# A change to a kernel

A Trainium2 kernel in raw Bass. Each change is traced through the code before it is run; then its result is given, and at the end why.

## The inputs

From the reference program:

~~~python
kernel_name = 'mk_cond_seq_d1_seqx_r4_3995c1'
~~~

The reference program's inputs, by name, type and shape:

~~~text
x: float32 [8, 512, 256]
cond_2048: float32 [8, 512]
mask_BxS_ff1: float32 [8, 512]
L0_cond_norm_w: float32 [256]
L0_cond_norm_b: float32 [256]
L0_cond_q_w: float32 [256, 256]
L0_cond_q_b: float32 [256]
L0_cond_k_w: float32 [256, 256]
L0_cond_k_b: float32 [256]
L0_cond_v_w: float32 [256, 256]
L0_cond_v_b: float32 [256]
L0_cond_emb_w: float32 [512, 512]
L0_cond_emb_b: float32 [512]
L0_cond_sb_norm_w: float32 [256]
L0_cond_sb_norm_b: float32 [256]
L0_cond_out_w: float32 [256, 256]
L0_cond_out_b: float32 [256]
~~~

## The kernel

This version passes the check below. Parts that the changes do not touch are left out, as marked.

~~~python
from contextlib import ExitStack
import concourse.bass as bass
from concourse import mybir
F32 = mybir.dt.float32
BF16 = mybir.dt.bfloat16
ALU = mybir.AluOpType
ACT = mybir.ActivationFunctionType
AXIS_X = mybir.AxisListType.X
P = 128
B, T, D = 8, 512, 256
HEADS = 16
HD = D // HEADS
TE = 512
EPS = 1e-5
MASKED = 1000000.0
CH = T // P
KD = D // P
KE = TE // P
GH = 4
NG = HEADS // GH
GC = GH * HD
STEPS = NG * CH
UNITS = STEPS * GH
MAX_LEAD = 6
PAIRS = GH // 2
P_SLOTS = 4
ST_BANKS = 2
# ... lines 28 to 30 left out
ROWS_PROD = 3 * HD
# ... lines 32 to 34 left out
VW = 32
# ... lines 36 to 42 left out
A, Z, AZ = (0,), (1,), (0, 1)
JOBS = {
    0: ("proj", 3, 0, Z), 1: ("outp", 1, -2, A), 2: ("outp", 1, -2, Z),
    3: ("proj", 0, 1, A), 4: ("proj", 0, 1, Z), 5: ("vproj", 0, 1, A), 6: ("vproj", 0, 1, Z),
    7: ("proj", 1, 1, A), 8: ("proj", 1, 1, Z), 9: ("vproj", 1, 1, A), 10: ("vproj", 1, 1, Z),
    11: ("proj", 2, 1, A), 12: ("proj", 2, 1, Z), 13: ("outp", 0, -1, A), 14: ("outp", 0, -1, Z),
    15: ("proj", 3, 1, A),
}
FIRST_JOBS = {1: ("xturn", 0, 1, AZ), 2: ("xturn", 1, 1, AZ), 3: ("proj", 0, 1, AZ), 5: ("vproj", 0, 1, AZ),
              6: ("proj", 1, 1, AZ), 7: ("vproj", 1, 1, AZ), 8: ("proj", 2, 1, AZ), 15: ("proj", 3, 1, A)}
SIDE = {0: ("xturn", 0, 1), 1: ("yturn", 3, -1), 2: ("xturn", 1, 1), 5: ("yturn", 0, 0), 7: ("hturn", 0, -1),
        9: ("yturn", 1, 0), 10: ("hturn", 1, -1), 13: ("yturn", 2, 0)}
LAST_JOBS = {0: ("proj", 3, 0, Z), 1: ("outp", 1, -2, A), 2: ("outp", 1, -2, Z)}
LAST_SIDE = {1: ("yturn", 3, -1), 5: ("yturn", 0, 0), 6: ("hturn", 0, -1), 7: ("hturn", 1, -1),
             9: ("yturn", 1, 0), 13: ("yturn", 2, 0)}
# ... lines 58 to 64 left out
LATE = {(2, 1): ("proj", 3, 0), (6, 1): ("proj", 0, 1), (11, 1): ("hturn", 0, -1), (10, 1): ("proj", 1, 1),
        (12, 0): ("hturn", 1, -1), (14, 1): ("proj", 2, 1)}
LATE_FIRST = {(11, 0): ("proj", 1, 1), (14, 1): ("proj", 2, 1)}
X_STAT = {(11, 0): (0,), (11, 2): (1,), (12, 2): (2,), (13, 1): (3,), (15, 0): (4,)}
Y_STAT = {(2, 2): (0,), (3, 0): (1,), (3, 2): (2,), (4, 0): (3, 4)}
X_STAT_FIRST = 5
TURN_STEP = 8
EMBEDDING = {(0, 13): 0, (0, 14): 1, (1, 1): 2, (1, 2): 3}
EMBEDDING_LOADS = (0, 1, 2, 3, 5, 6, 7, 9, 10)
WARM_FIRST = {2: 5, 8: 4}
# ... lines 75 to 81 stand in the diff
    kind, i, db = table[step][0:3]
    return (kind, i, b + db) + table[step][3:]
def of_loop(b, first, middle, last):
    return first if isinstance(b, int) and b == -1 else last if isinstance(b, int) and b == B - 1 else middle
def wide(b, t):
    return isinstance(b, int) and b == B - 1 and t >= WIDE_STEP
def short(b, t):
    return isinstance(b, int) and b == B - 1 and t >= SHORT_STEP
def job_at(b, step):
    if step < 0:
        b, step = b - 1, step + STEPS
    return work_at(of_loop(b, FIRST_JOBS, JOBS, LAST_JOBS), b, step)
def side_at(b, step):
    if step < 0:
        b, step = b - 1, step + STEPS
    return work_at(of_loop(b, {}, SIDE, LAST_SIDE), b, step)
# ... lines 98 to 104 left out
def exists(batch):
    return not isinstance(batch, int) or 0 <= batch < B
def job_exists(kind, b, db):
    if isinstance(b, int) and b == B and kind in ("hturn", "outp"):
        return False
    return exists(b + db)
def wait(engine, semaphore, count):
    if not isinstance(count, int) or count > 0:
        engine.wait_ge(semaphore, count)
def wait_apart(engine, met, semaphore, count):
    if not isinstance(count, int):
        engine.wait_ge(met, 1)
    wait(engine, semaphore, count)
def attention_layer(nc, x, cond, mask, norm_w, norm_b, q_w, q_b, k_w, k_b, v_w, v_b,
                    emb_w, emb_b, sb_w, sb_b, out_w, out_b, out):
    with ExitStack() as ctx:
# ... lines 121 to 124 left out
        def sem(name):
            return ctx.enter_context(nc.semaphore(name))
        w_qk = sb("w_qk", [P, KD, NG, 2 * GC])
        w_v = sb("w_v", [P, KD, D])
        w_o = sb("w_o", [P, KD, D])
        w_e = sb("w_e", [P, KE, 2 * D])
# ... lines 131 to 136 left out
        vb_row = sb("vb_row", [P, D])
        ob_row = sb("ob_row", [P, D])
        ident = sb("ident", [P, P])
        exponent = sb("exponent", [P, CH])
# ... lines 141 to 156 left out
        x_in = sb("x_in", [P, CH, D])
        spacer = sb("spacer", [P, 1])
# ... lines 159 to 163 left out
        x_norm = sb("x_norm", [P, CH, D])
# ... lines 165 to 168 left out
        q_rows = sb("q_rows", [P, NG, GH, T], BF16)
        k_rows = sb("k_rows", [P, NG, GH, T], BF16)
        negmax = sb("negmax", [P, 2, GH * CH])
        max_parts = sb("max_parts", [GH * CH, 2, 2, P], BF16)
        v_plain = sb("v_plain", [P, CH, D])
        v_biased = sb("v_biased", [P, CH, GC])
        v_rows = sb("v_rows", [P, CH, HEADS, VW])
        probs = sb("probs", [P, P_SLOTS, GH, T])
        y_t = sb("y_t", [P, T])
        y_recip = sb("y_recip", [P, CH, GH])
        y = sb("y", [P, CH, D])
        y_stats = sb("y_stats", [P, CH, 6])
        y_mv = sb("y_mv", [P, CH, 2])
        y_last_stats = sb("y_last_stats", [P, CH, 2, 6])
        y_negmean = sb("y_negmean", [P, CH])
        y_vareps = sb("y_vareps", [P, CH])
        y_rstd = sb("y_rstd", [P, CH])
        y_norm = sb("y_norm", [P, CH, D])
        h_tanh = sb("h_tanh", [P, KD, T])
        h_lin = sb("h_lin", [P, KD, T])
        h_t = sb("h_t", [P, KD, T])
        last_warm = sb("last_warm", [P, 1])
        x_res = sb("x_res", [P, CH, D])
        out_sb = sb("out_sb", [P, CH, D])
        st_ps = [psum(f"st_ps{i}", [P, T]) for i in range(ST_BANKS)]
        mx_ps = [psum(f"mx_ps{i}", [P, 2, T]) for i in range(PAIRS)]
        pv_ps = psum("pv_ps", [P, T])
        job_ps = psum("job_ps", [P, T])
        qk_dram = nc.dram_tensor("qk_dram", (NG, COPIES, HD, 2 * GH, T), BF16, kind="Internal").ap()
# ... lines 198 to 218 left out
        mask_col_ready = sem("mask_col_ready")
        silu_ready = sem("silu_ready")
        cond_turned = sem("cond_turned")
        cond_ready = sem("cond_ready")
        emb_ready = sem("emb_ready")
        emb_loaded = sem("emb_loaded")
        maskp_ready = sem("maskp_ready")
        setup_chain = sem("setup_chain")
        pool_chain = sem("pool_chain")
# ... lines 228 to 233 stand in the diff
        last_out = sem("last_out")
        max_ready = sem("max_ready")
        st_ready = sem("st_ready")
        pv_done = sem("pv_done")
        turned = {k: sem(f"{k}_done") for k in ("proj", "yturn", "cturn", "xturn", "hturn", "outp", "vproj")}
        max_done = sem("max_done")
        exp_done = sem("exp_done")
        full_ready = sem("full_ready")
        part0_ready = sem("part0_ready")
# ... lines 243 to 251 left out
        recip_ready = sem("recip_ready")
        y_ready = sem("y_ready")
        x_bn = sem("x_bn")
        y_bn = sem("y_bn")
# ... lines 256 to 258 left out
        y_stat_ready = sem("y_stat_ready")
        y_rstd_ready = sem("y_rstd_ready")
# ... lines 261 to 266 left out
        h_ready = sem("h_ready")
# ... lines 268 to 273 left out
        def emptied(kind, i, batch):
            if kind == "proj":
                return full_ready, NG * batch + i + 1
            if kind == "yturn":
                return y_ready, NG * batch + i + 1
            of = {"xturn": xt_ready, "vproj": v_plain_ready, "hturn": h_lin_ready, "outp": out_ready}[kind]
            return of, 2 * batch + i + 1
        first_ps = {("xturn", 0): job_ps[:, :], ("xturn", 1): mx_ps[0][:, 0, :], ("proj", 0): mx_ps[0][:, 1, :],
                    ("vproj", 0): mx_ps[1][:, 0, :], ("proj", 1): mx_ps[1][:, 1, :], ("vproj", 1): job_ps[:, :],
                    ("proj", 2): st_ps[0][:, :], ("proj", 3): job_ps[:, :]}
        def job_bank(kind, i, b):
            return first_ps[kind, i] if isinstance(b, int) and b == -1 else job_ps[:, :]
        def side_bank(b, t):
            return job_ps[:, :] if short(b, t) else mx_ps[0][:, 0, :]
        def bank_freed(t, b):
            if isinstance(b, int) and b == -1:
# ... lines 290 to 292 left out
            for back in range(t - 1, t - STEPS, -1):
                if isinstance(b, int) and b == 0 and back < 0:
# ... lines 295 to 306 left out
        last_ps = [[mx_ps[i][:, k, :] for k in range(KD)] for i in range(2)]
        last_out_ps = [st_ps[0], pv_ps, job_ps, st_ps[1]]
        late_out_ps = [job_ps, st_ps[1]]
        wide_ps = [st_ps[0][:, :], st_ps[1][:, :], mx_ps[1][:, 0, :], mx_ps[1][:, 1, :]]
        def st_bank(b, t, h):
            return wide_ps[h] if wide(b, t) else st_ps[h % ST_BANKS][:, :]
        def in_prologue(batch, i):
            return isinstance(batch, int) and batch == 0 and i < NG - 1
        def last_body(b):
            return isinstance(b, int) and b == B
        def copies(i, side, own, rest):
            heads = slice(side * GH + PAIRS * own, side * GH + PAIRS * (own + 1))
            of = qk_dram[i, rest:rest + PARTS, :, heads, :].rearrange("s l h t -> l s (h t)")
            return of if side == 0 else of[:, ::-1]
        def fill_rows(engine, i, half, own):
            at = HALF * half + PARTS
            heads = slice(PAIRS * own, PAIRS * (own + 1))
            filled = own_filled[i] if half == own else rest_filled[i]
            for side, rows in enumerate((q_rows, k_rows)):
                engine.dma_start(rows[at:at + ROWS_PROD, i, heads, :].rearrange("p h t -> p (h t)"),
                                 copies(i, side, own, half != own)).then_inc(filled, 16)
        def fill_halves(engine, i, halves, n):
            engine.wait_ge(copies_saved, 16 * PARTS * (n + 1))
            for half in halves:
                fill_rows(engine, i, half, half)
            engine.wait_ge(rest_saved, 16 * (n + 1))
            for half in halves:
                fill_rows(engine, i, half, 1 - half)
        def max_row(g, part):
            return q_rows[ROW_MAX + part:ROW_MAX + part + 1, g, :, :].rearrange("p h (c t) -> p (h c) t", t=P)
        block = ctx.enter_context(nc.Block())
        @block.tensor
        def _(pe):
            def keep_warm(ps, count):
                for _ in range(count):
                    pe.matmul(ps[:, :], warm_in[:, 0:P], warm_in[:, :], start=True, stop=True)
            pe.wait_ge(warm_ready, 1)
            keep_warm(pv_ps, 8)
            pe.wait_ge(consts_ready, 1)
            pe.wait_ge(mask_loaded, 16)
            for c in range(CH):
                mm = pe.transpose(st_ps[0][:, c * B:(c + 1) * B], mask_in[:, c * P:(c + 1) * P], ident[0:B, 0:B])
            mm.then_inc(mask_turned, 1)
            keep_warm(pv_ps, WARM_MASK)
            def turn_cond():
                pe.wait_ge(silu_ready, 1)
                for k in range(KE):
                    mm = pe.transpose(st_ps[1][:, k * B:(k + 1) * B], cond_silu[:, k * P:(k + 1) * P], ident[0:B, 0:B])
                mm.then_inc(cond_turned, 1)
            def embedding(m):
# ... lines 357 to 362 left out
                for k in range(KE):
                    mm = pe.matmul(job_ps[:, m * B:(m + 1) * B], w_e[:, k, m * P:(m + 1) * P], cond_t[:, k, :],
                                   start=(k == 0), stop=(k == KE - 1))
                mm.then_inc(emb_ready, 1)
            def max_quad(b, t):
                ahead = t + MAX_LEAD
                mb, step = (b, ahead) if ahead < STEPS else (b + 1, ahead - STEPS)
# ... lines 370 to 374 left out
                first = isinstance(mb, int) and mb == 0
                for j in range(PAIRS):
                    if first and step == 0:
# ... lines 378 to 383 left out
                    wait(pe, max_done, PAIRS * (STEPS * mb + step - 1) + j + 1)
                    if j == 0 and side_at(b, t - 1) and not short(b, t - 1):
                        wait(pe, *emptied(*side_at(b, t - 1)))
# ... lines 387 to 389 left out
                    for half in range(2):
                        base, h = HALF * half, PAIRS * half + j
                        pe.matmul(mx_ps[j][:, half, :], q_rows[base:base + ROWS_MX, g, h, c * P:(c + 1) * P],
                                  k_rows[base:base + ROWS_MX, g, h, :], start=True, stop=True,
                                  tile_position=(base, 0)).then_inc(max_ready, 1)
                    if first:
                        keep_warm(pv_ps, WARM_MAX.get((step, j), 0))
            def max_turn(b, t):
# ... lines 398 to 400 left out
                pe.wait_ge(max_done, PAIRS * CH * (NG * d + i + 1))
                pe.transpose(mx_ps[1][0:GH * CH, 0, 0:P], negmax[:, i % 2, :], ident[:, :]).then_inc(turned["cturn"], 1)
            def st_unit(b, t, h):
# ... lines 404 to 406 left out
                if c == 0 and h == 0:
                    pe.wait_ge(rest_filled[g], REST_DMAS * 16 * (b + 1))
                    pe.wait_ge(max_filled[g], 2 * 16 * (b + 1))
                    if isinstance(b, int) and b == 0 and g == 0:
                        pe.wait_ge(cond_ready, 1)
                        pe.wait_ge(part0_ready, NG - 1)
                u = GH * t + h
                if wide(b, t) and t > WIDE_STEP:
                    pe.wait_ge(exp_done, UNITS * b + u - GH + 1)
                elif wide(b, t) and h >= ST_BANKS:
                    pe.wait_ge(max_done, PAIRS * STEPS * B)
# ... lines 418 to 422 left out
            def pv_step(b, t):
                b, t = (b, t - 1) if t else (b - 1, STEPS - 1)
                if not exists(b):
                    return
                g, c = t // CH, t % CH
                if c == 0:
                    pe.wait_ge(v_ready, NG * b + g + 1)
                    wait(pe, yt_ready, NG * b + g)
                pe.wait_ge(exp_done, UNITS * b + GH * (t + 1))
                for h in range(GH):
# ... lines 433 to 451 stand in the diff
                        for c in range(2):
                            mm = pe.transpose(last_ps[half][k][:, c * P:(c + 1) * P],
                                              y_norm[:, 2 * half + c, k * P:(k + 1) * P], ident[:, :])
                        mm.then_inc(last_turned, 1)
                for half in range(2):
                    if half == 1:
                        pe.wait_ge(out_ready, 2 * (B - 1))
                    for k in range(KD):
                        pe.wait_ge(last_h, KD * half + k + 1)
                        for c in range(2):
                            tok = (2 * half + c) * P
                            mm = pe.matmul(last_out_ps[2 * half + c][:, 0:D], h_t[:, k, tok:tok + P], w_o[:, k, :],
                                           start=(k == 0), stop=(k == KD - 1))
                            if k == KD - 1:
                                mm.then_inc(last_chunk, 1)
            def turn_x(ps, i, d):
                pe.wait_ge(x_norm_ready, CH * (d + 1))
                for c in range(CH):
                    mm = pe.transpose(ps[:, c * P:(c + 1) * P], x_norm[:, c, i * P:(i + 1) * P], ident[:, :])
                return mm
            def job(t, b):
                if not job_at(b, t):
                    return
                kind, i, d, halves = job_at(b, t)
# ... lines 476 to 478 left out
                if isinstance(b, int) and (b, t - 1) in EMBEDDING:
                    pe.wait_ge(setup_chain, 6 + EMBEDDING[b, t - 1] + 1)
                if kind == "proj":
                    if isinstance(d, int) and d == 0 and i == 0:
                        pe.wait_ge(qk_loaded, QK_DMAS * 16)
                    pe.wait_ge(xt_ready, KD * (d + 1))
                    for k in halves:
                        mm = pe.matmul(ps, w_qk[:, k, i, :], x_norm_t[:, k, :], start=(k == 0), stop=(k == KD - 1))
                elif kind == "vproj":
                    if isinstance(d, int) and d == 0:
                        pe.wait_ge(v_loaded, V_DMAS * 16)
                    pe.wait_ge(xt_ready, KD * (d + 1))
                    for c in halves:
                        tok = (2 * i + c) * P
                        for k in range(KD):
                            mm = pe.matmul(ps[:, c * D:(c + 1) * D], x_norm_t[:, k, tok:tok + P], w_v[:, k, :],
                                           start=(k == 0), stop=(k == KD - 1))
                elif kind == "xturn":
                    turn_x(ps, i, d).then_inc(turned["xturn"], 1)
                    return
                else:
                    pe.wait_ge(h_ready, KD * (d + 1))
                    for c in halves:
                        tok = (2 * i + c) * P
                        for k in range(KD):
                            mm = pe.matmul(ps[:, c * D:(c + 1) * D], h_t[:, k, tok:tok + P], w_o[:, k, :],
                                           start=(k == 0), stop=(k == KD - 1))
                if 1 in halves:
                    mm.then_inc(turned[kind], 1)
            def side(t, b):
                if not side_at(b, t):
                    return
                kind, i, d = side_at(b, t)
                ps = side_bank(b, t)
                if isinstance(b, int):
                    for back in range(t - 1, t - STEPS, -1):
                        if side_at(b, back):
                            wait(pe, *emptied(*side_at(b, back)))
# ... lines 517 to 520 left out
                mb, step = (b, ahead) if ahead < STEPS else (b + 1, ahead - STEPS)
                if not exists(mb):
                    mb, step = B - 1, STEPS - 1
                if not short(b, t):
                    pe.wait_ge(max_done, PAIRS * (STEPS * mb + step) + 1)
                if kind == "yturn":
                    pe.wait_ge(yt_ready, NG * d + i + 1)
                    for c in range(CH):
                        mm = pe.transpose(ps[:, c * P:(c + 1) * P], y_t[:, c * P:(c + 1) * P], ident[:, :])
                elif kind == "xturn":
                    mm = turn_x(ps, i, d)
                else:
                    pe.wait_ge(y_norm_ready, CH * (d + 1))
                    for c in range(CH):
                        mm = pe.transpose(ps[:, c * P:(c + 1) * P], y_norm[:, c, i * P:(i + 1) * P], ident[:, :])
                mm.then_inc(turned[kind], 1)
            def body(b):
                for t in range(STEPS):
# ... lines 539 to 544 left out
                        st_unit(b, t, 3)
                    pv_step(b, t)
                    if not short(b, t):
                        max_quad(b, t)
                    if not wide(b, t):
                        st_unit(b, t, 2)
                        st_unit(b, t, 3)
                    if short(b, t):
                        max_turn(b, t)
                        max_quad(b, t)
# ... lines 555 to 566 stand in the diff
                        keep_warm(pv_ps, WARM_FIRST[t])
                if last_body(b):
                    last_rows()
            run(pe, body)
        @block.scalar
        def _(act):
            act.wait_ge(cond_loaded, 16)
            act.activation(cond_tanh[:, :], cond_in[:, :], ACT.Tanh, scale=0.5).then_inc(tanh_ready, 1)
            act.wait_ge(norm_loaded, 2 * 16)
            def exp_unit(b, t, h):
                if not exists(b):
                    return
                u = GH * t + h
                if h == 0:
                    wait(act, pv_done, STEPS * b + t - P_SLOTS + 1)
                act.wait_ge(st_ready, UNITS * b + u + 1)
                act.activation(probs[:, t % P_SLOTS, h, :], st_bank(b, t, h), ACT.Exp).then_inc(exp_done, 1)
            def read_job(b, t, half):
# ... lines 585 to 588 left out
                if kind == "proj" and half == 1:
# ... lines 590 to 596 left out
                elif half == 1:
                    return
                elif kind == "proj":
                    act.wait_ge(turned["proj"], NG * d + i + 1)
# ... lines 601 to 604 left out
                elif kind == "vproj":
                    act.wait_ge(turned["vproj"], 2 * d + i + 1)
                    wait(act, v_biased_ready, NG * d)
                    act.copy(v_plain[:, 2 * i:2 * i + 2, :], ps.rearrange("p (c f) -> p c f", f=D)
                             ).then_inc(v_plain_ready, 1)
            def read_xturn(ps, i, d):
                act.wait_ge(turned["xturn"], KD * d + i + 1)
                wait(act, turned["proj"], NG * d)
                act.activation(x_norm_t[:, i, :], ps, ACT.Identity, bias=nb_col[:, i:i + 1],
                               scale=nw_col[:, i:i + 1]).then_inc(xt_ready, 1)
            def read_side(b, t):
                if not side_at(b, t):
                    return
                kind, i, d = side_at(b, t)
                if kind == "xturn":
                    read_xturn(mx_ps[0][:, 0, :], i, d)
                elif kind == "hturn":
                    act.wait_ge(turned["hturn"], KD * d + i + 1)
                    act.wait_ge(mod_ready, d + 1)
                    wait(act, h_ready, KD * d)
                    act.activation(h_lin[:, i, :], side_bank(b, t), ACT.Identity, bias=mod_now[:, 1, i:i + 1],
                                   scale=mod_now[:, 0, i:i + 1]).then_inc(h_lin_ready, 1)
            def tanh_of_h(b, t):
                of = of_loop(b, {}, TANH, LAST_TANH)
                if t not in of or not side_at(b, of[t]):
                    return
                _, i, d = side_at(b, of[t])
# ... lines 632 to 641 left out
            def load_embedding(n):
                with nc.allow_non_contiguous_dma(reason="small vectors, once"):
                    loads = [(w_e[:, k, :], emb_w[k * P:(k + 1) * P, :]) for k in range(KE)]
                    loads += [(sbw_col[:, :], sb_w.rearrange("(k p) -> p k", p=P)),
                              (sbb_col[:, :], sb_b.rearrange("(k p) -> p k", p=P)),
                              (eb_col[:, :], emb_b.rearrange("(k p) -> p k", p=P)),
                              (ob_row[:, :], out_b.rearrange("(a n) -> a n", a=1).broadcast_to((P, D))),
                              (w_o[:, :, :], out_w.rearrange("(k p) n -> p k n", p=P))]
                    assert len(loads) == len(EMBEDDING_LOADS) == EMB_DMAS
                    dst, src = loads[n]
                    act.dma_start(dst, src).then_inc(emb_loaded, 16)
            def yt_copy(b, t):
                n = t // CH - 1
                b, g = (b, n) if n >= 0 else (b - 1, NG - 1)
                if not exists(b):
# ... lines 657 to 662 stand in the diff
                    exp_unit(b, t, 0)
                    exp_unit(b, t, 1)
                    read_job(b, t - 1, 1)
                    tanh_of_h(b, t)
                    if t % CH == 0:
                        yt_copy(b, t)
                    if isinstance(b, int) and b == 0 and t in EMBEDDING_LOADS:
                        load_embedding(EMBEDDING_LOADS.index(t))
                    exp_unit(b, t, 2)
# ... lines 672 to 674 left out
                if isinstance(b, int) and b == -1:
                    place_first_max()
                if last_body(b):
                    last_rows()
            def last_rows():
                act.activation(last_warm[:, :], eb_col[:, 0:1], ACT.Silu)
                act.wait_ge(turned["outp"], 2 * (B - 1))
                for half in range(2):
                    at = half * 2 * P
                    for k in range(KD):
                        act.wait_ge(last_turned, KD * half + k + 1)
                        act.activation(h_t[:, k, at:at + 2 * P], last_ps[half][k][:, 0:2 * P], ACT.Silu,
# ... lines 687 to 691 left out
        def _(dve):
            dve.memset(warm_in[:, :].bitcast(F32), 0.0).then_inc(warm_ready, 1)
            dve.memset(k_rows[0:HALF + P // 4, 0:NG // 2, :, :].bitcast(F32), TWO_ONES).then_inc(k_preset, 1)
            def mask_rows():
                dve.wait_ge(mask_loaded, 16)
                dve.tensor_scalar(mask_bias[:, :], mask_in[:, :], -1.0, MASKED, ALU.add, ALU.mult).then_inc(setup_chain, 1)
# ... lines 698 to 708 left out
                dve.tensor_copy(mask_col[:, :, :], st_ps[0][:, 0:CH * B].rearrange("p (c b) -> p c b", b=B)
                                ).then_inc(mask_col_ready, 1)
            def silu_of_cond():
                dve.wait_ge(tanh_ready, 1)
                dve.scalar_tensor_tensor(cond_tanh[:, :], cond_tanh[:, :], 1.0, cond_in[:, :], ALU.add, ALU.mult
                                         ).then_inc(setup_chain, 1)
                dve.wait_ge(setup_chain, 6)
                dve.tensor_scalar(cond_silu[:, :], cond_tanh[:, :], 0.5, None, ALU.mult).then_inc(silu_ready, 1)
# ... lines 717 to 723 left out
            def read_embedding(half):
                dve.wait_ge(emb_ready, KD * (half + 1))
                for m in range(KD * half, KD * (half + 1)):
                    dve.tensor_scalar(emb_t[:, m, :], job_ps[:, m * B:(m + 1) * B], eb_col[:, m:m + 1],
                                      1.0 if m < KD else 0.0, ALU.add, ALU.add).then_inc(setup_chain, 1)
            def mix_embedding():
                dve.wait_ge(setup_chain, 6 + 2 * KD)
                for k in range(KD):
                    dve.tensor_scalar(mod_full[:, 0, k, :], emb_t[:, k, :], sbw_col[:, k:k + 1], None, ALU.mult)
                    dve.scalar_tensor_tensor(mod_full[:, 1, k, :], emb_t[:, k, :], sbb_col[:, k:k + 1], emb_t[:, KD + k, :],
                                             ALU.mult, ALU.add).then_inc(setup_chain, 1)
                dve.wait_ge(setup_chain, 6 + 3 * KD)
                dve.tensor_scalar(mod_half[:, :, :, :], mod_full[:, :, :, :], 0.5, None, ALU.mult).then_inc(setup_done, 1)
            def max_pair(b, t, j):
                ahead = t + MAX_LEAD
                mb, step = (b, ahead) if ahead < STEPS else (b + 1, ahead - STEPS)
# ... lines 740 to 742 left out
                if c == 0 and j == 0:
                    wait(dve, turned["cturn"], NG * mb + g - 1)
                dve.wait_ge(max_ready, 2 * (PAIRS * (STEPS * mb + step) + j + 1))
                by_pair = negmax[:, g % 2, :].rearrange("p (a j c) -> p a j c", a=2, c=CH)
                dve.tensor_reduce(by_pair[:, :, j, c], mx_ps[j][:, :, :], AXIS_X, ALU.max, negate=True).then_inc(max_done, 1)
            def stats(src, raw, c, ready):
                dve.bn_stats(raw[:, c, :], src[:, c, :]).then_inc(ready, 1)
            def moments(raw, mv, negmean, vareps, bn, ready, d):
                dve.wait_ge(bn, CH * (2 * d + 1))
                dve.memset(spacer[:, :], 0.0)
                for c in range(CH):
                    dve.bn_aggr(mv[:, c, :], raw[:, c, :]).then_inc(bn, 1)
                dve.wait_ge(bn, CH * (2 * d + 2))
                dve.tensor_scalar(negmean[:, :], mv[:, :, 0], -1.0, None, ALU.mult)
                dve.tensor_scalar(vareps[:, :], mv[:, :, 1], EPS, None, ALU.add).then_inc(ready, 1)
            def half_norm(src, dst, negmean, rstd, rstd_ready, norm_ready, d):
                dve.wait_ge(rstd_ready, d + 1)
                for c in range(1, CH):
                    dve.tensor_scalar(dst[:, c, :], src[:, c, :], negmean[:, c:c + 1], rstd[:, c:c + 1],
                                      ALU.add, ALU.mult).then_inc(norm_ready, 1)
            def split_max(b, t):
                if not turn_at(b, t):
                    return
                i, d = turn_at(b, t)
                ps, n = mx_ps[1][0:GH * CH, 0, 0:P], NG * d + i
                dve.wait_ge(turned["cturn"], n + 1)
                if not isinstance(d, int) or n >= 2:
                    lap, slot = (d, i - 2) if i >= 2 else (d - 1, i - 2 + NG)
                    dve.wait_ge(max_filled[slot], 2 * 16 * (lap + 1))
                dve.tensor_copy(max_parts[:, i % 2, 0, :], ps).then_inc(split_chain, 1)
                dve.wait_ge(split_chain, n + 1)
# ... lines 774 to 780 stand in the diff
                    wait(dve, y_ready, NG * d + i)
                    dve.reciprocal(y_recip[:, :, :], by_head[:, :, :, HD]).then_inc(recip_ready, 1)
                    dve.wait_ge(recip_ready, NG * d + i + 1)
                    wait(dve, y_norm_ready, CH * d)
                    dve.tensor_tensor(y[:, :, i * GC:(i + 1) * GC].rearrange("p c (h l) -> p c h l", l=HD),
                                      by_head[:, :, :, 0:HD],
                                      y_recip[:, :, :].unsqueeze(3).broadcast_to((P, CH, GH, HD)),
                                      ALU.mult).then_inc(y_ready, 1)
                if job_at(b, t) and job_at(b, t)[0] == "outp" and 1 in job_at(b, t)[3]:
                    _, i, d, _ = job_at(b, t)
                    dve.wait_ge(turned["outp"], 2 * d + i + 1)
                    dve.wait_ge(res_ready, d + 1)
                    wait(dve, out_saved, 2 * 16 * d)
                    dve.tensor_tensor(out_sb[:, 2 * i:2 * i + 2, :], job_ps[:, :].rearrange("p (c f) -> p c f", f=D),
                                      x_res[:, 2 * i:2 * i + 2, :], ALU.add).then_inc(out_ready, 1)
            def late_job(b, t, place):
# ... lines 797 to 804 left out
                elif kind == "hturn":
                    dve.wait_ge(h_tanh_ready, KD * d + i + 1)
                    wait(dve, turned["outp"], 2 * d)
                    dve.scalar_tensor_tensor(h_t[:, i, :], h_tanh[:, i, :], 1.0, h_lin[:, i, :], ALU.add, ALU.mult
                                             ).then_inc(h_ready, 1)
# ... lines 810 to 817 left out
            def y_stat(d, at):
                if at == 0:
                    dve.wait_ge(y_ready, NG * (d + 1))
                    wait(dve, y_norm_ready, CH * d)
                if at < CH:
                    stats(y, y_stats, at, y_bn)
                else:
                    moments(y_stats, y_mv, y_negmean, y_vareps, y_bn, y_stat_ready, d)
            def stats_at(b, t, place):
                first = isinstance(b, int) and b == -1
                if exists(b + 2) and not first:
                    for at in X_STAT.get((t, place), ()):
                        x_stat(b + 2, at)
                if first and (t, place) == (X_STAT_FIRST, 0):
                    for at in range(CH + 1):
                        x_stat(1, at)
# ... lines 834 to 844 stand in the diff
                dve.wait_ge(out_saved, 2 * 16 * (B - 2))
# ... lines 846 to 867 stand in the diff
                    dve.wait_ge(last_chunk, c + 1)
                    dve.tensor_tensor(x_norm[:, c, :], last_out_ps[c][:, 0:D], x_in[:, c, :],
                                      ALU.add).then_inc(last_out, 1)
            def body(b):
                if isinstance(b, int) and b == -1:
                    for at in range(CH + 1):
                        x_stat(0, at)
                    half_norm(x_in, x_norm, x_negmean, x_rstd, x_rstd_ready, x_norm_ready, 0)
                    mask_rows()
# ... lines 877 to 879 left out
                for t in range(STEPS):
                    if isinstance(b, int) and EMBEDDING.get((b, t - 1)) in (1, 3):
# ... lines 882 to 885 left out
                    split_max(b, t)
                    max_pair(b, t, 0)
                    late_job(b, t, 1)
                    stats_at(b, t, 1)
                    max_pair(b, t, 1)
                    late_job(b, t, 2)
                    stats_at(b, t, 2)
                    if t == 3 and isinstance(b, int) and b == 1:
                        mix_embedding()
# ... lines 895 to 902 stand in the diff
        @block.gpsimd
        def _(pool):
            pool.memset(ident[:, :], 1.0).then_inc(pool_chain, 1)
            pool.memset(exponent[:, :], -0.5)
            pool.memset(zero[:, :], 0.0).then_inc(pool_chain, 1)
            pool.wait_ge(pool_chain, 2)
            pool.affine_select(ident[:, :], ident[:, :], pattern=[[-1, P]], compare_op=ALU.is_equal, fill=0.0,
                               base=0, channel_multiplier=1).then_inc(consts_ready, 1)
            pool.wait_ge(consts_ready, 1)
            def preset_q(first):
                groups, done = slice(first, first + 2), 3 * first // 2
                pool.memset(q_rows[0:HALF + P // 4, groups, :, :].bitcast(F32), 0.0).then_inc(q_preset, 1)
                pool.wait_ge(q_preset, done + 1)
                pool.memset(q_rows[0:P // 4, groups, 0:PAIRS, :].bitcast(F32), TWO_ONES).then_inc(q_preset, 1)
                pool.wait_ge(q_preset, done + 2)
                pool.memset(q_rows[HALF:HALF + P // 4, groups, PAIRS:GH, :].bitcast(F32), TWO_ONES).then_inc(q_preset, 1)
                pool.wait_ge(q_preset, done + 3)
# ... lines 920 to 923 left out
            def preset_v():
                pool.memset(v_rows[:, :, :, :], 0.0).then_inc(pool_chain, 1)
                pool.wait_ge(pool_chain, 3)
                pool.memset(v_rows[:, :, :, HD:HD + 1], 1.0).then_inc(pool_chain, 1)
                pool.wait_ge(pool_chain, 4)
            def root(vareps, rstd, stat_ready, rstd_ready, d):
                pool.wait_ge(stat_ready, d + 1)
                pool.tensor_tensor(rstd[:, :], vareps[:, :], exponent[:, :], ALU.pow).then_inc(rstd_ready, 1)
            def scale(src, dst, negmean, rstd, rstd_ready, norm_ready, d, chunks):
                wait_apart(pool, consts_ready, rstd_ready, d + 1)
                for c in range(chunks):
# ... lines 935 to 945 stand in the diff
                if not exists(b + db):
                    return
                n = NG * (b + db) + i
                if not in_prologue(b + db, i):
                    pool.wait_ge(full_ready, n + 1)
                    wait(pool, copies_saved, 16 * PARTS * n)
                    pool.tensor_tensor(qk_parts[:, 0, :], qk_full[:, :], zero[:, :].broadcast_to((P, T)), ALU.add
                                       ).then_inc(part0_ready, 1)
                pool.wait_ge(part0_ready, n + 1)
# ... lines 955 to 964 left out
            def values(b, g):
# ... lines 966 to 970 left out
                pool.tensor_tensor(v_biased[:, :, :], v_plain[:, :, g * GC:(g + 1) * GC],
                                   vb_row[:, g * GC:(g + 1) * GC].unsqueeze(1).broadcast_to((P, CH, GC)),
                                   ALU.add).then_inc(v_biased_ready, 1)
                pool.wait_ge(v_biased_ready, n + 1)
                wait(pool, pv_done, STEPS * (b - 1) + CH * (g + 1))
                pool.tensor_tensor(v_rows[:, :, g * GH:(g + 1) * GH, 0:HD],
                                   v_biased[:, :, :].rearrange("p c (h l) -> p c h l", l=HD),
                                   mask_now[:, :].unsqueeze(2).unsqueeze(3).broadcast_to((P, CH, GH, HD)),
                                   ALU.mult).then_inc(v_ready, 1)
            def x_norms(d, chunks):
                wait(pool, turned["xturn"], KD * d)
                root(x_vareps, x_rstd, x_stat_ready, x_rstd_ready, d)
                scale(x_in, x_norm, x_negmean, x_rstd, x_rstd_ready, x_norm_ready, d, chunks)
            def body(b):
                if isinstance(b, int) and b == -1:
# ... lines 986 to 990 left out
                if exists(b + 1):
                    if isinstance(b, int) and b == -1:
# ... lines 993 to 996 left out
                if exists(b - 1):
                    if not last_body(b):
                        wait(pool, turned["hturn"], KD * (b - 1))
                        root(y_vareps, y_rstd, y_stat_ready, y_rstd_ready, b - 1)
                        scale(y, y_norm, y_negmean, y_rstd, y_rstd_ready, y_norm_ready, b - 1, CH)
                if not (isinstance(b, int) and b == -1):
                    take_rest(b, 0, 1)
                    take_part2(b, 0, 1)
                if exists(b - 1):
                    wait(pool, h_lin_ready, KD * (b - 1))
                    if isinstance(b, int) and b == 1:
# ... lines 1008 to 1010 left out
                if last_body(b):
                    pool.tensor_tensor(x_in[:, :, :], x_in[:, :, :],
                                       ob_row[:, :].unsqueeze(1).broadcast_to((P, CH, D)), ALU.add).then_inc(res_ready, 1)
                elif exists(b - 1):
                    pool.wait_ge(res_loaded, 16 * b)
                    pool.tensor_tensor(x_res[:, :, :], x_res[:, :, :],
                                       ob_row[:, :].unsqueeze(1).broadcast_to((P, CH, D)), ALU.add).then_inc(res_ready, 1)
                if isinstance(b, int) and b == B - 1:
                    for i in range(KD):
                        pool.wait_ge(h_tanh_ready, KD * (B - 2) + i + 1)
                        pool.wait_ge(turned["outp"], 2 * (B - 2))
                        pool.tensor_tensor(h_tanh[:, i, :], h_tanh[:, i, :], h_lin[:, i, :], ALU.mult).then_inc(h_mixed, 1)
                        pool.wait_ge(h_mixed, i + 1)
                        pool.tensor_tensor(h_t[:, i, :], h_tanh[:, i, :], h_lin[:, i, :], ALU.add).then_inc(h_ready, 1)
                if last_body(b):
# ... lines 1026 to 1028 left out
                if isinstance(b, int) and b == -1:
# ... lines 1030 to 1041 left out
        def _(sp):
# ... lines 1043 to 1046 left out
            with nc.allow_non_contiguous_dma(reason="small vectors, once"):
# ... lines 1048 to 1051 left out
                loads = [(w_qk[:, k, :, n * GC:(n + 1) * GC], w[k * P:(k + 1) * P, :].rearrange("p (g c) -> p g c", c=GC))
                         for k in range(KD) for n, w in enumerate((q_w, k_w))]
                for n, src in enumerate((q_b, k_b)):
                    loads.append((qkb_col[n * GC:(n + 1) * GC, :], src.rearrange("(g c) -> c g", c=GC)))
# ... lines 1056 to 1059 left out
                sp.dma_start(vb_row[:, :], v_b.rearrange("(a n) -> a n", a=1).broadcast_to((P, D))).then_inc(v_loaded, 16)
# ... lines 1061 to 1064 left out
            def spread(b, i, db):
                d, n = b + db, NG * (b + db) + i
                def save(copy, part, ready):
                    sp.wait_ge(ready, n + 1)
                    sp.dma_start(qk_dram[i, copy].rearrange("l h t -> h l t"), qk_parts[:, part, :]
                                 ).then_inc(rest_saved if copy == PARTS else copies_saved, 16)
                first = isinstance(d, int) and d == 0
# ... lines 1072 to 1075 left out
                if exists(d):
                    save(2, 1, part1_ready)
                    save(3, 2, part2_ready)
                    if first and i == 0:
# ... lines 1080 to 1082 left out
                    if first and i == 2:
                        sp.wait_ge(k_preset, 2)
                        sp.wait_ge(q_preset, 6)
                    for half in range(2):
                        sp.dma_start(k_rows[HALF * half:HALF * half + PARTS, i, PAIRS * half:PAIRS * (half + 1), :],
                                     mask_dram[bass.ds(d, 1)].rearrange("a s t -> (a s) t").unsqueeze(1).broadcast_to(
                                         (PARTS, PAIRS, T))).then_inc(own_filled[i], 16)
                if exists(d):
                    fill_halves(sp, i, range(1 if first and i < 2 else 2), n)
            def place_max(b, i):
# ... lines 1093 to 1096 left out
                for part in range(1 if isinstance(d, int) and d == 0 and g == 0 else 2):
                    sp.dma_start(max_row(g, part), max_parts[:, g % 2, part:part + 1, :]).then_inc(max_filled[g], 16)
# ... lines 1099 to 1102 left out
            def body(b):
                spread(b, 3, 0)
                if exists(b - 2) and not last_body(b):
                    save_out(b - 2, 1)
                if exists(b - 1) and not last_body(b):
# ... lines 1108 to 1110 left out
                if exists(b + 2) and not (isinstance(b, int) and b == -1):
# ... lines 1112 to 1115 left out
                if exists(b - 1) and not (isinstance(b, int) and b >= B - 1):
# ... lines 1117 to 1120 left out
            for first, stop in ((0, 2), (2, 3)):
                sp.wait_ge(last_out, stop)
                sp.dma_start(batch_of(out_dram, B - 1)[:, first:stop, :], x_norm[:, first:stop, :]).then_inc(out_saved, 16)
# ... lines 1124 to 1127 left out
def kernel(**inputs):
# ... lines 1129 to 1138 left out
    args.append(nc.dram_tensor("out_0", (B, T, D), F32, kind="ExternalOutput").ap())
# ... lines 1140 to 1142 left out
~~~

## The check

Each version is built for the chip and then run in the instruction-level simulator with its race detector on. The run must end, and the outputs must be finite and agree with the reference within bounds. A version can fail by a data race, a semaphore race, a deadlock, NaN or inf, wrong values, a read of memory that it has not written, or a refusal by the build. The simulator fills memory that was never written with NaN and refuses most reads of bytes that still belong to an earlier tile.

## Change 1, to the kernel above

~~~diff
--- before.py
+++ after.py
@@ -75,7 +75,6 @@
 WARM_MASK = 12
 WARM_MAX = {(0, 0): 3, (0, 1): 3, (1, 0): 3, (1, 1): 3, (2, 0): 3, (2, 1): 3, (3, 0): 3, (3, 1): 6,
             (4, 0): 3, (4, 1): 3, (5, 0): 3, (6, 0): 3}
-WARM_LAST = 6
 def work_at(table, b, step):
     if step not in table or not job_exists(table[step][0], b, table[step][2]):
         return None
@@ -228,6 +227,8 @@
         split_chain = sem("split_chain")
         setup_done = sem("setup_done")
         last_norm = [sem(f"last_norm{i}") for i in range(2)]
+        last_yt = sem("last_yt")
+        last_y = sem("last_y")
         last_turned = sem("last_turned")
         last_h = sem("last_h")
         last_chunk = sem("last_chunk")
@@ -433,19 +434,27 @@
                     mm = pe.matmul(pv_ps[VW * h:VW * (h + 1), :], v_rows[:, c, g * GH + h, :], probs[:, t % P_SLOTS, h, :],
                                    start=(c == 0), stop=(c == CH - 1), tile_position=(0, VW * h), skip_group_check=True)
                 mm.then_inc(pv_done, 1)
-            def late_out(i, halves):
-                if i == 0 and 0 in halves:
-                    pe.wait_ge(h_ready, KD * (B - 1))
-                    pe.wait_ge(y_ready, NG * (B - 1) + NG - 1)
-                for c in halves:
-                    tok = (2 * i + c) * P
-                    for k in range(KD):
-                        mm = pe.matmul(late_out_ps[i][:, c * D:(c + 1) * D], h_t[:, k, tok:tok + P], w_o[:, k, :],
-                                       start=(k == 0), stop=(k == KD - 1))
-                if 1 in halves:
-                    mm.then_inc(turned["outp"], 1)
+            def late_out(i, c, features):
+                tok = (2 * i + c) * P
+                for k in features:
+                    mm = pe.matmul(late_out_ps[i][:, c * D:(c + 1) * D], h_t[:, k, tok:tok + P], w_o[:, k, :],
+                                   start=(k == 0), stop=(k == KD - 1))
+                return mm
+            def last_yturn():
+                pe.wait_ge(h_ready, KD * (B - 1))
+                pe.wait_ge(y_ready, NG * B - 1)
+                late_out(0, 0, range(1))
+                pe.wait_ge(max_done, PAIRS * STEPS * B)
+                for half in range(2):
+                    pe.wait_ge(last_yt, half + 1)
+                    for c in range(2 * half, 2 * half + 2):
+                        mm = pe.transpose(last_ps[0][half][:, c * P:(c + 1) * P], y_t[:, c * P:(c + 1) * P], ident[:, :])
+                    mm.then_inc(last_y, 1)
+                late_out(0, 0, range(1, KD))
+                late_out(0, 1, range(KD)).then_inc(turned["outp"], 1)
+                late_out(1, 0, range(KD))
+                late_out(1, 1, range(KD)).then_inc(turned["outp"], 1)
             def last_rows():
-                keep_warm(st_ps[0], WARM_LAST)
                 for half in range(2):
                     pe.wait_ge(last_norm[half], 2)
                     for k in range(KD):
@@ -555,12 +564,11 @@
                     job(t, b)
                     if isinstance(b, int) and (b, t) in EMBEDDING:
                         embedding(EMBEDDING[b, t])
-                    if last_body(b) and t == 0:
-                        late_out(0, A)
+                    if last_body(b):
+                        if t == 1:
+                            last_yturn()
+                        continue
                     side(t, b)
-                    if last_body(b) and t == 1:
-                        late_out(0, Z)
-                        late_out(1, AZ)
                     if isinstance(b, int) and b == -1 and t == TURN_STEP:
                         turn_cond()
                     if isinstance(b, int) and b == -1 and t in WARM_FIRST:
@@ -657,6 +665,11 @@
                     return
                 act.wait_ge(pv_done, STEPS * b + CH * (g + 1))
                 wait(act, turned["yturn"], NG * b + g)
+                if isinstance(b, int) and (b, g) == (B - 1, NG - 1):
+                    for half in range(2):
+                        tok = slice(2 * P * half, 2 * P * (half + 1))
+                        act.copy(y_t[:, tok], pv_ps[:, tok]).then_inc(last_yt, 1)
+                    return
                 act.copy(y_t[:, :], pv_ps[:, :]).then_inc(yt_ready, 1)
             def body(b):
                 for t in range(STEPS):
@@ -774,7 +787,7 @@
                 dve.tensor_tensor(max_parts[:, i % 2, 1, :], ps, max_parts[:, i % 2, 0, :],
                                   ALU.subtract).then_inc(max_split, 1)
             def read_job(b, t):
-                if side_at(b, t) and side_at(b, t)[0] == "yturn":
+                if side_at(b, t) and side_at(b, t)[0] == "yturn" and not last_body(b):
                     _, i, d = side_at(b, t)
                     by_head = side_bank(b if t >= 0 else b - 1, t if t >= 0 else t + STEPS).rearrange("p (c h w) -> p c h w", h=GH, w=VW)
                     dve.wait_ge(turned["yturn"], NG * d + i + 1)
@@ -834,11 +847,34 @@
                 if exists(b - 1) and not last_body(b):
                     for at in Y_STAT.get((t, place), ()):
                         y_stat(b - 1, at)
-            def last_stats(part):
-                dve.wait_ge(y_ready, NG * (B - 1) + NG - 1 + part)
-                first, stop = ((0, D - GC), (D - GC, D))[part]
+            def last_stats():
+                dve.wait_ge(y_ready, NG * B - 1)
                 for c in range(CH):
-                    dve.bn_stats(y_last_stats[:, c, part, :], y[:, c, first:stop]).then_inc(y_bn, 1)
+                    dve.bn_stats(y_last_stats[:, c, 0, :], y[:, c, 0:D - GC]).then_inc(y_bn, 1)
+            def last_half(half):
+                chunks = slice(2 * half, 2 * half + 2)
+                by_head = last_ps[0][half][:, :].rearrange("p (c h w) -> p c h w", h=GH, w=VW)[:, chunks]
+                dve.wait_ge(last_y, half + 1)
+                dve.reciprocal(y_recip[:, chunks, :], by_head[:, :, :, HD]).then_inc(recip_ready, 1)
+                dve.wait_ge(recip_ready, NG * B + half)
+                dve.tensor_tensor(y[:, chunks, D - GC:D].rearrange("p c (h l) -> p c h l", l=HD), by_head[:, :, :, 0:HD],
+                                  y_recip[:, chunks, :].unsqueeze(3).broadcast_to((P, 2, GH, HD)), ALU.mult).then_inc(y_ready, 1)
+                dve.wait_ge(y_ready, NG * B + half)
+                done = 2 * CH * (B - 1) + CH + CH * half
+                for c in range(2 * half, 2 * half + 2):
+                    dve.bn_stats(y_last_stats[:, c, 1, :], y[:, c, D - GC:D]).then_inc(y_bn, 1)
+                dve.wait_ge(y_bn, done + 2)
+                dve.memset(spacer[:, :], 0.0)
+                for c in range(2 * half, 2 * half + 2):
+                    dve.bn_aggr(y_mv[:, c, :], y_last_stats[:, c, :, :].rearrange("p a s -> p (a s)")).then_inc(y_bn, 1)
+                dve.wait_ge(y_bn, done + CH)
+                dve.tensor_scalar(y_negmean[:, chunks], y_mv[:, chunks, 0], -1.0, None, ALU.mult)
+                dve.tensor_scalar(y_vareps[:, chunks], y_mv[:, chunks, 1], EPS, None, ALU.add).then_inc(y_stat_ready, 1)
+            def last_norm_half(half):
+                dve.wait_ge(y_rstd_ready, B + half)
+                c = 2 * half + 1
+                dve.tensor_scalar(y_norm[:, c, :], y[:, c, :], y_negmean[:, c:c + 1], y_rstd[:, c:c + 1],
+                                  ALU.add, ALU.mult).then_inc(last_norm[half], 1)
             def late_sum(i):
                 dve.wait_ge(turned["outp"], 2 * (B - 2) + i + 1)
                 dve.wait_ge(res_ready, B - 1)
@@ -846,22 +882,12 @@
                 dve.tensor_tensor(out_sb[:, 2 * i:2 * i + 2, :], late_out_ps[i][:, :].rearrange("p (c f) -> p c f", f=D),
                                   x_res[:, 2 * i:2 * i + 2, :], ALU.add).then_inc(out_ready, 1)
             def last_rows():
-                done = 2 * CH * (B - 1)
-                dve.wait_ge(y_bn, done + 2 * CH)
-                dve.memset(spacer[:, :], 0.0)
-                for c in range(CH):
-                    dve.bn_aggr(y_mv[:, c, :], y_last_stats[:, c, :, :].rearrange("p a s -> p (a s)")).then_inc(y_bn, 1)
-                dve.wait_ge(y_bn, done + 3 * CH)
-                dve.tensor_scalar(y_negmean[:, :], y_mv[:, :, 0], -1.0, None, ALU.mult)
-                dve.tensor_scalar(y_vareps[:, :], y_mv[:, :, 1], EPS, None, ALU.add).then_inc(y_stat_ready, 1)
-                late_sum(0)
-                dve.wait_ge(y_rstd_ready, B)
+                last_half(0)
+                last_half(1)
                 dve.wait_ge(turned["hturn"], KD * (B - 1))
                 for half in range(2):
-                    c = 2 * half + 1
-                    dve.tensor_scalar(y_norm[:, c, :], y[:, c, :], y_negmean[:, c:c + 1], y_rstd[:, c:c + 1],
-                                      ALU.add, ALU.mult).then_inc(last_norm[half], 1)
-                late_sum(1)
+                    last_norm_half(half)
+                    late_sum(half)
                 dve.wait_ge(res_ready, B)
                 dve.wait_ge(turned["xturn"], KD * B)
                 for c in range(CH):
@@ -895,8 +921,8 @@
                     if t == TURN_STEP - 1 and isinstance(b, int) and b == -1:
                         dve.wait_ge(cond_turned, 1)
                         dve.tensor_copy(cond_t[:, :, :], st_ps[1][:, 0:KE * B].rearrange("p (k b) -> p k b", b=B)).then_inc(cond_ready, 1)
-                    if last_body(b) and 0 < t < 3:
-                        last_stats(t - 1)
+                    if last_body(b) and t == 1:
+                        last_stats()
                 if last_body(b):
                     last_rows()
             run(dve, body, B - 2)
@@ -935,11 +961,12 @@
                     pool.tensor_scalar(dst[:, c, :], src[:, c, :], negmean[:, c:c + 1], rstd[:, c:c + 1],
                                        ALU.add, ALU.mult).then_inc(norm_ready, 1)
             def last_norms():
-                pool.wait_ge(y_stat_ready, B)
-                pool.tensor_tensor(y_rstd[:, :], y_vareps[:, :], exponent[:, :], ALU.pow).then_inc(y_rstd_ready, 1)
-                pool.wait_ge(y_rstd_ready, B)
                 for half in range(2):
-                    c = 2 * half
+                    chunks, c = slice(2 * half, 2 * half + 2), 2 * half
+                    pool.wait_ge(y_stat_ready, B + half)
+                    pool.tensor_tensor(y_rstd[:, chunks], y_vareps[:, chunks], exponent[:, chunks], ALU.pow
+                                       ).then_inc(y_rstd_ready, 1)
+                    pool.wait_ge(y_rstd_ready, B + half)
                     pool.tensor_scalar(y_norm[:, c, :], y[:, c, :], y_negmean[:, c:c + 1], y_rstd[:, c:c + 1],
                                        ALU.add, ALU.mult).then_inc(last_norm[half], 1)
             def take_rest(b, i, db):
~~~

### Trace

1. Hunks in order.
   - `WARM_LAST` is removed.
   - Semaphores `last_yt` and `last_y` are added.
   - PE: `late_out` is cut finer, `last_yturn` is new (banks `mx_ps[0][:, 0]`, `mx_ps[0][:, 1]`, `job_ps`, `st_ps[1]`), and the warm matmuls into `st_ps[0]` go.
   - PE body: the last body skips `side` and calls `last_yturn` at t=1.
   - ACT: the last `yt_copy` becomes two half copies on `last_yt`.
   - DVE: `read_job` skips the last yturn; `last_stats`, `last_half` and `last_norm_half` replace the whole-tile forms; `late_sum` moves.
   - DVE body: `last_stats()` runs at t=1.
   - Pool: `last_norms` works by halves.

2. Does anything still need the skipped work? For b=8, `of_loop` gives the middle tables. `SIDE[1]` is yturn 3 of batch 7. xturn and the other yturns name batch 8 or 9 and do not exist, and hturn and outp are refused by `job_exists`. So `side` had one task, now in `last_yturn`. The other statements after `continue` test b == -1. `pv_step(8, 0)`, which does (7, 15), stands before it.

3. ACT copy. `yt_copy(8, 0)` gives n=-1, so b=7, g=3, and the new branch is taken. It waits `pv_done` ≥ 112+16=128, raised by `pv_step(8, 0)`, and `turned["yturn"]` ≥ 31, so earlier readers of `y_t` are finished. The copies cover columns 0:256 and 256:512, and `last_yt` reaches 1, then 2. PE half 0 reads chunks 0 and 1 after 1; half 1 reads chunks 2 and 3 after 2. Each transposed byte is covered.

4. Counts nobody raises now: `yt_ready` stops at 31 and `turned["yturn"]` at 31. The printed `yt_ready` wait in `pv_step` peaks at NG*7+3=31. The wait for yturn 32 sat in DVE `read_job`, which `not last_body(b)` skips. Could that skip also drop yturn 2 of batch 7, at step 13? The DVE `read_job` call is left out. The old code ran `last_stats(1)` at t=2 waiting for `y_ready` 32, which fits a lag of one step; the skip then meets only (7, 15), which is empty.

5. PE start of `last_yturn`. It waits `h_ready` ≥ 14 and `y_ready` ≥ 31, the old `late_out` numbers. `y_ready` 31 means that DVE finished reading yturn 2, whichever of `job_ps` or `mx_ps[0]` it used. `max_done` ≥ 2*16*8=256 equals the total number of reductions, so both `mx_ps[0]` banks have been read. No matmul or reduction that follows is needed to reach 256.

6. The group in `job_ps[:, 0:256]` opens with k=0, then four transposes run, then k=1 closes it. Would the transposes clear its bits? They write `mx_ps[0][:, 0]` and `mx_ps[0][:, 1]`. The Trainium skill's PSUM page limits a clear to the bank written, so the sum survives. `late_out(0, 1)` starts after that group is complete, and a clear touches bits, not data.

7. `turned["outp"]` stands at 12 after batches 0 to 5. The new increments give 13 after chunk 1 of i=0 and 14 after i=1. `late_sum(0)` waits 13 and `late_sum(1)` waits 14; ACT `last_rows` waits 14 before overwriting `h_t`. `late_sum(0)` may read `job_ps` while PE writes `st_ps[1]`, a separate bank.

8. DVE `last_half` counts.
   - `recip_ready` is 31 before; it becomes 32, then 33; the waits are 32+half.
   - `y_ready` is 31, then 32, then 33; same waits.
   - `y_bn` is 56 after seven batches and 60 after `last_stats`. Half 0: done=60, stats give 62, aggregates 64, waits 62 and 64. Half 1: done=64, then 66 and 68, waits 66 and 68.
   - `y_stat_ready` goes 7, 8, 9; Pool waits 8 and 9. `y_rstd_ready` also goes 7, 8, 9, and both users wait 8+half.

9. Operands. `last_ps[0][half]` viewed as (c h w) is [P, 4, 4, 32]; `chunks` selects columns 0:256 or 256:512, exactly those PE wrote in that bank. The reciprocal takes [P, 2, 4] into `y_recip[:, chunks, :]`. The multiply has one PSUM input, one SBUF input, and a [P, 2, 4, 16] shape on every side. Pool touches only SBUF in columns `chunks`.

10. Dropped waits: `y_norm_ready` ≥ 28 before `y` is overwritten is absent in `last_half`. The same DVE stream met it for yturns 0 to 2 of batch 7. `y_recip` and its last reader are closed by `y_ready` ≥ 31 in `last_stats`. Reuse of `y_negmean`, `y_vareps` and `y_rstd` follows the batch 6 scaling, which that 28 covers.

11. Half against half. While Pool scales chunk 0, DVE writes `y`, `y_mv` and `y_negmean` only in columns 2:4. Pool writes `y_rstd[:, 2:4]` while DVE reads column 1. `y_last_stats[:, c, 1]` is read after the `y_bn` wait, which also proves the four first-part stats. The bytes are disjoint or ordered.

12. Bank reuse is the sharp question: `last_rows` on PE at half 0, k=1 writes `mx_ps[0][:, 1]`, which `last_half(1)` reads. PE needs `last_norm[0]` ≥ 2, so DVE must have done `last_norm_half(0)`. That is issued after `last_half(1)`, whose `wait_ge(y_ready, NG*B + 1)` proves the multiply is complete. Pool's single increment cannot pass the wait. The first bank follows likewise.

13. Is `y_norm` free for Pool, which has no printed hturn wait there? Its `y_stat_ready` 8 descends from `last_y` 1, which PE raises after `h_ready` 14. Both batch 6 hturns precede that.

14. `last_out_ps` half 0 takes `st_ps[0]` and `pv_ps`. PE itself met `last_yt` ≥ 2, so both copies out of `pv_ps` are done; `st_ps[0]` was emptied before the `exp_done` wait of `pv_step(8, 0)`. Half 1 reuses `job_ps` and `st_ps[1]` only after `out_ready` ≥ 14, from both late sums.

15. A cycle? PE waits ACT's copies; these need only `pv_done` and `turned["yturn"]` ≥ 31. DVE waits `last_y`, raised before the rest of PE's late outputs. ACT waits `outp` 14, raised with no DVE work past `y_ready` 31. PE then waits DVE and Pool norms, which need `last_y`, the late outputs and old save counts. Half 1's output needs `late_sum(1)`, after `last_norm_half(1)`, whose Pool partner needs only `y_stat_ready` 9. No loop closes.

16. No fault is found. The riskiest access is the overwrite of `mx_ps[0][:, 1]` by the normalised transposes, closed by `dve.wait_ge(y_ready, NG * B + half)` ahead of `last_norm_half(0)`. The hidden `read_job` call leaves slight doubt. The forecast is a pass.

Verdict before the run: it passes the check (chance of passing: 89 in 100).

### Result

The version passed the check. It also gave the right result on a Trainium2 chip.

## Why change 1 passed

A near version deadlocked:

~~~text
DeadlockException: Deadlock detected!
simulate(): machine quiescent with 56 timeline(s) still parked — deadlock:
  core 0 I-2220: parked on SemWait { wait: SyncWait { sync_type: semaphore, id: 142, ant_name: Some("last_yt"), wait_mode: sem_ge_imm, wait_value: Some(1), wait_reg: None }, receive_overhead_ns: 29 }
  core 0 I-3247: parked on SemWait { wait: SyncWait { sync_type: semaphore, id: 156, ant_name: Some("outp_done"), wait_mode: sem_ge_imm, wait_value: Some(14), wait_reg: None }, receive_overhead_ns: 4 }
[cut]
~~~

From that version to this one:

~~~diff
--- before.py
+++ after.py
@@ -666,5 +666,5 @@
                 act.wait_ge(pv_done, STEPS * b + CH * (g + 1))
                 wait(act, turned["yturn"], NG * b + g)
-                if last_body(b):
+                if isinstance(b, int) and (b, g) == (B - 1, NG - 1):
                     for half in range(2):
                         tok = slice(2 * P * half, 2 * P * (half + 1))
~~~

The easiest place to break was the branch that feeds `last_yt`. `yt_copy(8, 0)` computes n = 0 // 4 - 1 = -1, and `b, g = (b, n) if n >= 0 else (b - 1, NG - 1)` rebinds `b` to 7 and `g` to 3. The branch therefore has to test the rebound pair, which `if isinstance(b, int) and (b, g) == (B - 1, NG - 1):` does. It raises `last_yt` to 1 and 2, the values `last_yturn` waits for.

The near version tested `last_body(b)`, which means b == 8. After rebinding b is 7. With n >= 0 in body 8, `exists(8)` is false and the function returns first. The branch was dead, and the whole copy raised `yt_ready`, which nothing printed awaits at 32.

The message shows this directly: I-2220 is parked on `last_yt` >= 1. The other printed park, `outp_done` >= 14, follows. PE stopped before either late-output increment, which left the count at 12, and `act.wait_ge(turned["outp"], 2 * (B - 1))` is likely I-3247. The rule comes from the code: a test sees the value rebound above it.

With the feed in place, `mx_ps[0]` is reused only after `last_norm[0]` reaches 2, which lies behind `last_half(1)`.

The trace in hindsight. The forecast was right. Step 3 decided it: it worked out b=7, g=3 before evaluating the new branch, then carried `last_yt` to 1 and 2. Recounted and right: 128 and 31 in step 3, 256 in step 5, 12 to 14 in step 7, and the 60, 64, 68 chain in step 8. Step 4 rested on the left-out call of DVE `read_job`, inferring a lag of one step from the old `last_stats(1)`. The pass settles the doubt: yturn 2 of batch 7 is read, since `y_ready` reaches 31.

To carry over. When a change adds a special case inside a helper that rebinds its batch index, evaluate the new test with the rebound value, and confirm that the branch is reached once and raises every count that the new waits need.
